# A change to a kernel

A Trainium2 kernel in Tile. Each change is traced through the code before it is run; then its result is given, and at the end why.

## The inputs

The reference program's inputs, by name, type and shape:

~~~text
x: float32 [8, 256, 512]
pos_BxS: int32 [8, 256]
cond_2048: float32 [8, 512]
mask_1x1xSxS_ff0: float32 [1, 1, 256, 256]
L0_cond_ln1_w: float32 [512]
L0_cond_ln1_tw: float32 [512, 512]
L0_cond_ln2_w: float32 [512]
L0_cond_ln2_tw: float32 [512, 512]
L0_cond_Wq: float32 [512, 512]
L0_cond_Wk: float32 [64, 512]
L0_cond_Wv: float32 [64, 512]
L0_cond_Wo: float32 [512, 512]
L0_cond_Wg: float32 [2048, 512]
L0_cond_Wu: float32 [2048, 512]
L0_cond_Wd: float32 [512, 2048]
L1_cond_Wqkv: float32 [1536, 512]
L1_cond_q_bias: float32 [512]
L1_cond_v_bias: float32 [512]
L1_cond_scale_mul_log: float32 [1, 16, 1, 1]
L1_cond_Wproj: float32 [512, 512]
L1_cond_bproj: float32 [512]
L1_cond_Wada: float32 [3072, 512]
L1_cond_bada: float32 [3072]
L1_cond_Wfc1: float32 [2048, 512]
L1_cond_bfc1: float32 [2048]
L1_cond_Wfc2: float32 [512, 2048]
L1_cond_bfc2: float32 [512]
L2_cond_W_ada: float32 [1024, 512]
L2_cond_b_ada: float32 [1024]
L2_cond_Wq: float32 [512, 512]
L2_cond_Wkd: float32 [128, 512]
L2_cond_Wku: float32 [128, 128]
L2_cond_Wvu: float32 [128, 128]
L2_cond_Wo: float32 [512, 512]
L3_cond_W1: float32 [8, 64, 256]
L3_cond_b1: float32 [8, 256]
L3_cond_W2: float32 [8, 256, 64]
L3_cond_b2: float32 [8, 64]
L3_cond_emb_W: float32 [512, 1024]
L3_cond_emb_b: float32 [1024]
L3_cond_ln_g: float32 [512]
L3_cond_ln_b: float32 [512]
L3_cond_out_W: float32 [512, 512]
L3_cond_out_b: float32 [512]
~~~

## The kernel

This version passes the check below. Parts that the changes do not touch are left out, as marked.

~~~python
import math
from contextlib import ExitStack
import numpy as np
import concourse.bacc as bacc
import concourse.bass as bass
import concourse.tile as tile
from concourse import mybir
from concourse.bass_utils import run_bass_kernel_spmd
from concourse.masks import make_identity
F32 = mybir.dt.float32
I32 = mybir.dt.int32
AF = mybir.ActivationFunctionType
# ... lines 13 to 15 left out
P = 128
B, S, D = 8, 256, 512
NT = B * S // P
TB = S // P
KC = D // P
BIG = 3.0e38
BUFS = {"mm": 2, "turn": 2}
MASKED = -1.0e30
VEC = {}
# ... lines 25 to 56 left out
def constants():
    f32 = np.float32
    freqs = (f32(1.0) / f32(10000.0) ** (np.arange(0, 32, 2, dtype=f32) / f32(32))).astype(f32)
    ang = np.arange(S, dtype=f32)[:, None] * freqs[None, :]
    cos = np.cos(ang.astype(np.float64)).astype(f32)
    sin = np.sin(ang.astype(np.float64)).astype(f32)
# ... lines 63 to 65 left out
    hidden = ((np.abs(k - i) > 64) & (k % 64 != 0)) | (k // P > i // P)
    mask = np.where(hidden, f32(MASKED), f32(0.0))
    mask = np.concatenate([mask[:P, :P], mask[P:, :]], 1)
# ... lines 69 to 73 left out
def layout(inputs):
    a = {k: np.asarray(v) for k, v in inputs.items()}
    def t(name):
        return np.ascontiguousarray(a[name].T)
# ... lines 78 to 89 left out
    rows = {
# ... lines 91 to 124 left out
class Program:
    def __init__(self, ctx, tc, d, out):
        self.ctx, self.tc, self.nc, self.d, self.out = ctx, tc, tc.nc, d, out
        self.n = 0
    def pool(self, ctx, name, bufs=1, psum=False):
        return ctx.enter_context(
            self.tc.tile_pool(
                name=name, bufs=bufs, reuse_waits="tile", **({"space": PSUM} if psum else {})
            )
        )
    def t(self, pool, shape, tag, bufs=None, dtype=F32):
        self.n += 1
        bufs = bufs or BUFS.get(tag)
        kw = {} if bufs is None else {"bufs": bufs}
        return pool.tile(list(shape), dtype, tag=tag, name=f"{tag}_{self.n}", **kw)
    def setup(self):
        nc, d, ctx = self.nc, self.d, self.ctx
        self.const = self.pool(ctx, "const")
        self.xp = self.pool(ctx, "xp")
        self.wqkvp = self.pool(ctx, "wqkvp")
        self.wop = self.pool(ctx, "wop")
        self.wbigp = self.pool(ctx, "wbigp")
# ... lines 147 to 151 left out
        self.pos = self.t(c, [P, NT], "pos", dtype=I32)
# ... lines 153 to 155 left out
        self.ident = self.t(c, [P, P], "ident")
        make_identity(nc, self.ident)
        self.neg_half = self.t(c, [P, 32], "neg_half")
# ... lines 159 to 163 left out
        self.mod1 = self.t(c, [P, 16, B], "mod1")
# ... lines 165 to 173 left out
    def v(self, name):
        at, n = VEC[name]
        return self.vec[:, at : at + n]
# ... lines 177 to 184 left out
    def cond_rows(self, ps, w, at, cond):
        m = self.t(ps, [P, D], "mm")
        for k in range(KC):
            for i, c in enumerate(at):
                self.nc.tensor.matmul(
# ... lines 190 to 193 left out
                    stop=(k == KC - 1),
                    skip_group_check=True,
                )
        return m
# ... lines 198 to 204 stand in the diff
            self.copy(i, rows[r, :], m[r, :])
        m = self.t(ps, [P, D], "mm")
        for c in range(KC):
            nc.tensor.transpose(
                m[:, c * P : (c + 1) * P], rows[:, c * P : (c + 1) * P], self.ident
            )
        m = m.rearrange("p (c r) -> p c r", c=KC)
        return [m[:, :, 32 * i : 32 * i + B] for i in range(len(at))]
    def ada_01_load(self):
        self.ada01 = self.t(self.wbigp, [P, KC, 4096], "wbig")
# ... lines 215 to 220 stand in the diff
    def ada_1_load(self):
        for i in range(3):
# ... lines 223 to 227 left out
    def ada_1(self, pool, ps):
        nc = self.nc
        for g in range(2):
            i = ROWS.index("bgamma1") + g
            nc.sync.dma_start(
                self.gammas[32 * g : 32 * g + B, :],
                self.d["rows"][i : i + 1, :].to_broadcast([B, D]),
            )
        m = self.cond_rows(ps, self.ada01, [1024, 1024 + D], self.scondT)
# ... lines 237 to 242 stand in the diff
            mod = self.mod1[:, 4 * i : 4 * i + 4, :]
            by = b[i // 2][:, 4 * (i % 2) : 4 * (i % 2) + 4, :]
            if i < 2:
# ... lines 246 to 251 stand in the diff
        self.load(w[:, :, 1024:2048], "emb_W")
        self.ada23 = w
    def ada_23(self, pool, ps):
        nc = self.nc
        ms = self.modulation(pool, ps, self.ada23, [0, D], self.condT)
        b = self.vb("b_ada")
        nc.vector.scalar_tensor_tensor(
# ... lines 259 to 264 stand in the diff
        nc.vector.scalar_tensor_tensor(
            s[:, 0:4, :], ms[0], 1.0, b[:, 0:4, :], ALU.add, ALU.add
        )
        nc.vector.tensor_tensor(s[:, 4:8, :], ms[1], b[:, 4:8, :], ALU.add)
        nc.vector.tensor_tensor(self.mod3[:, 0:4, :], s[:, 0:4, :], self.vb("ln_g"), ALU.mult)
        nc.vector.tensor_tensor(self.mod3[:, 4:8, :], s[:, 0:4, :], self.vb("ln_b"), ALU.mult)
# ... lines 271 to 296 stand in the diff
                self.nc.vector.tensor_copy(out, in_)
            else:
                self.nc.vector.tensor_scalar(out, in_, scale, None, ALU.mult)
        elif scale is None:
            self.nc.scalar.copy(out, in_)
        else:
            self.nc.scalar.activation(out, in_, AF.Copy, scale=scale)
    def modulated(self, i, out, in_, scale, shift):
        if shift is None:
            self.copy(i, out, in_, scale)
        elif i % 2 == 0:
# ... lines 308 to 314 stand in the diff
            m = self.t(ps, [P, 512], tag)
            for c in range(fit):
                for j, r in enumerate(rows):
                    self.nc.tensor.transpose(
                        m[:, c * per + j * P : c * per + (j + 1) * P],
                        r[:, (c0 + c) * P : (c0 + c + 1) * P],
                        self.ident,
                    )
            for c in range(fit):
                for b in range(per // S):
                    evacuate(
                        c0 + c + b,
                        hT[:, c0 + c, b * S : (b + 1) * S],
                        m[:, c * per + b * S : c * per + (b + 1) * S],
# ... lines 329 to 334 stand in the diff
            try:
                next(steps)
            except StopIteration as end:
                return end.value
# ... lines 339 to 357 stand in the diff
        a = self.t(pool, [P, D], "rope_a", 2)
        b = self.t(pool, [P, D], "rope_b", 2)
        def halves(t):
            return t[:, :w].rearrange("p (h t e) -> p h t e", t=2, e=half)
        def spread(t, s):
            return t[:, s, :].unsqueeze(1).to_broadcast([P, heads, half])
        q, av, bv = halves(in_), halves(a), halves(b)
        for s in range(2):
# ... lines 366 to 373 stand in the diff
        wide = [n * P for n in key_tiles]
# ... lines 375 to 388 stand in the diff
            rows = P // hd
            for j0 in range(0, 4, rows):
                for q in range(TB):
                    for j in range(j0, j0 + rows):
# ... lines 393 to 398 left out
        def softmax(s):
            tot = self.t(pool, [P, 4, TB], "tot", 3)
            inv = self.t(pool, [P, 4, TB], "inv", 3)
# ... lines 402 to 408 stand in the diff
                        low, s[j].rearrange("p (q k) -> p q k", q=TB), AX.X, ALU.max, negate=True
                    )
                for q in range(TB):
                    cols = slice(at[q], at[q] + wide[q])
# ... lines 413 to 419 left out
                    nc.scalar.activation(
                        p[:, cols], src[:, cols], AF.Exp, bias=low[:, q : q + 1], scale=sign,
                        accum_out=tot[:, j, q : q + 1],
                    )
                ps_.append(p)
# ... lines 425 to 443 stand in the diff
            for n, (k, q) in enumerate(pairs):
                nc.tensor.transpose(
                    m[:, n * P : (n + 1) * P],
# ... lines 447 to 455 stand in the diff
                for k in range(TB):
                    mine = [n for n, (kk, q) in enumerate(pairs) if kk == k]
                    q0 = pairs[mine[0]][1]
                    for i in range(per):
                        j = c * per + i
                        nc.tensor.matmul(
                            o[i * hd : (i + 1) * hd, c * S + q0 * P : (c + 1) * S],
                            value(got[b][1], g, j, k),
                            pT[j][:, mine[0] * P : (mine[-1] + 1) * P],
                            start=(k == 0),
# ... lines 466 to 513 stand in the diff
            self.inv_freq.unsqueeze(1).to_broadcast(shape),
# ... lines 515 to 521 stand in the diff
        def less(out, k, c):
            nc.vector.scalar_tensor_tensor(out, k, -c, ang, ALU.mult, ALU.add)
# ... lines 524 to 530 stand in the diff
            (low, LOW[0]), (high, HIGH[3]), (low, LOW[1]), (high, HIGH[4]), (low, LOW[2]),
            (high, HIGH[5]),
        ):
            less(ang, k, c)
        fold = rounded(ang, 2 * math.pi)
# ... lines 536 to 548 stand in the diff
            pool = self.pool(ctx, "a0")
            ps = self.pool(ctx, "a0ps", psum=True)
            for i in range(TB):
# ... lines 552 to 556 left out
            wo = self.t(self.wop, [P, KC, D], "wo")
            self.load(wo, "wo0T")
            for i in range(TB, 2 * TB):
                self.load_x(i)
# ... lines 561 to 575 stand in the diff
                    cs = cos[:, i, 0:1, :].to_broadcast([P, 2, 32])
# ... lines 577 to 589 stand in the diff
                    nc.scalar.copy(v[:, t, :], kv[:, 64:128])
                    kr = self.t(pool, [P, 2, 64], "kr", 2)
# ... lines 592 to 598 stand in the diff
                        nc.tensor.transpose(
                            m[:, c * P : (c + 1) * P], qr[:, c * P : (c + 1) * P], self.ident
                        )
                    self.copy(
                        t, qT[:, :, tok], m.rearrange("p (c q) -> p c q", c=KC), 0.125
                    )
# ... lines 605 to 618 stand in the diff
                    return (
                        lambda q: qT[rows, c, q * P : (q + 1) * P],
                        lambda n: kT[rows, 0:n],
                    )
                got[b] = (scores, v)
            def finish(b, ctxT):
# ... lines 625 to 636 stand in the diff
        views = []
        for i, name in enumerate(names):
            n = self.d[name].shape[0] // P
            view = flat[:, 8192 * i : 8192 * (i + 1)].rearrange("p (k f) -> p k f", k=n)
            self.load(view, name)
            views.append(view)
        self.big = views
    def mlp(self, ps, n_tiles, width, unit, down, h, finish):
        nc = self.nc
        ahead = h(0)
        for c in range(NT // n_tiles):
            hT = ahead
# ... lines 649 to 656 left out
            last = None
            for i in range(n):
# ... lines 659 to 661 left out
                last = a
                if i == 1 and c + 1 < NT // n_tiles:
                    ahead = h(c + 1)
# ... lines 665 to 667 left out
    def layer0_mlp(self):
        nc = self.nc
        with ExitStack() as ctx:
# ... lines 671 to 676 left out
            def h(c):
                return self.h(
                    pool, ps, "tr", range(4 * c, 4 * c + 4), 1e-6, self.mod0, 4, None, rms=True,
                    bufs=2,
                )
            def unit(hT, i):
                cols = slice(i * P, (i + 1) * P)
# ... lines 684 to 692 left out
            def finish(i, o):
                nc.vector.tensor_tensor(self.x[i], self.x[i], o, ALU.add)
# ... lines 695 to 700 left out
    def gamma(self, pool, ps, tag, b, g, pick_tag="pick", pick_bufs=1):
        rows = slice(32 * g, 32 * g + B)
        pick = self.t(pool, [64, P], pick_tag, pick_bufs)[rows, :]
        self.nc.vector.tensor_copy(
            pick, self.ident[rows, 32 * g + b : 32 * g + b + 1].to_broadcast([B, P])
        )
        m = self.t(ps, [P, 512], tag)
        self.nc.tensor.matmul(m, pick, self.gammas[rows, :], start=True, stop=True)
        t = self.t(pool, [P, D], "gamma", 1)
        self.nc.scalar.copy(t, m)
        return t
    def gated(self, pool, x, o, bias, gamma, tag="y", bufs=2):
        nc = self.nc
        y = self.t(pool, [P, D], tag, bufs)
        nc.vector.tensor_tensor(y, o, bias, ALU.add)
        nc.gpsimd.tensor_tensor(y, y, gamma, ALU.mult)
        nc.gpsimd.tensor_tensor(x, x, y, ALU.add)
    def layer1_attention(self):
        nc, d = self.nc, self.d
        with ExitStack() as ctx:
            pool = self.pool(ctx, "a1")
            ps = self.pool(ctx, "a1ps", psum=True)
            w, wo = self.w1qkv, self.w1o
            q_bias = self.row(pool, "q_bias")
            bproj = self.row(pool, "bproj")
            bias = self.t(pool, [P, TB * S], "bias")
# ... lines 727 to 731 left out
            nc.sync.dma_start(sm, d["sm_log"].to_broadcast([P, 16]))
            nc.vector.tensor_scalar(sm, sm, float(np.log(np.float32(100.0))), None, ALU.min)
            nc.scalar.activation(sm, sm, AF.Exp)
            self.load_big("wfc1T", "wfc2T")
            def heads(t):
# ... lines 737 to 768 stand in the diff
                    nc.gpsimd.tensor_tensor(ss, ss, self.neg_half, ALU.pow)
                    nc.gpsimd.tensor_tensor(ss[:, 0:16], ss[:, 0:16], sm, ALU.mult)
# ... lines 771 to 790 stand in the diff
                        lambda q: qT[rows, g, q * P : (q + 1) * P],
                        lambda n: kT[rows, g, 0:n],
# ... lines 793 to 810 stand in the diff
        with ExitStack() as ctx:
            pool = self.pool(ctx, "m1")
            ps = self.pool(ctx, "m1ps", psum=True)
# ... lines 814 to 830 left out
            def finish(i, o):
                b, t = divmod(i, TB)
                if t == 0:
                    gammas[b] = self.gamma(pool, ps, "tr", b, 1)
                self.gated(pool, self.x[i], o, bfc2, gammas[b])
# ... lines 836 to 844 left out
    def layer2(self):
        nc, d = self.nc, self.d
        with ExitStack() as ctx:
            pool = self.pool(ctx, "a2")
            ps = self.pool(ctx, "a2ps", psum=True)
            w, wo = self.w2, self.w2o
# ... lines 851 to 854 left out
            mask = self.t(pool, [P, 384], "mask")
            nc.sync.dma_start(mask, d["mask2"])
            self.load_layer3()
            def project(b, got):
                hT = yield from self.h_steps(
                    pool, ps, "mm", [TB * b, TB * b + 1], 1e-5, self.mod2, 0, 4
# ... lines 861 to 882 stand in the diff
                    )
                    ka, kb = self.rope(pool, kv, cs, sn, 4, 16)
                    nc.scalar.copy(v[:, t, :], kv[:, 128:256])
# ... lines 886 to 892 stand in the diff
                        nc.tensor.transpose(
                            m[:, c * P : (c + 1) * P], qr[:, c * P : (c + 1) * P], self.ident
                        )
                    self.copy(
                        t, qT[:, :, tok], m.rearrange("p (c q) -> p c q", c=KC),
                        1.0 / math.sqrt(32.0),
                    )
# ... lines 900 to 906 stand in the diff
                        lambda q: qT[rows, g, q * P : (q + 1) * P],
                        lambda n: kT[rows, 0:n],
                    )
                got[b] = (scores, v)
            def finish(b, ctxT):
# ... lines 912 to 925 stand in the diff
        self.w3a = w[:, 0:1024].rearrange("p (c f) -> p c f", c=4)
        self.nc.sync.dma_start(self.w3a, self.d["w1"])
# ... lines 928 to 934 left out
    def layer3(self):
        nc = self.nc
        n_tiles = 4
        n_chunks = NT // n_tiles
        b1 = self.v("b1")
        b2 = self.v("b2")
        with ExitStack() as ctx:
            pool = self.pool(ctx, "l3")
            ps = self.pool(ctx, "l3ps", psum=True)
            out_b = self.row(pool, "out_b")
            def turned(c):
                xT = self.t(pool, [P, KC, n_tiles * P], "xT", 1)
                rows = [self.x[n_tiles * c + t] for t in range(n_tiles)]
                self.feature_major(
                    ps, "turn", rows, xT, lambda i, out, in_, k, b: self.copy(i, out, in_)
                )
                return xT
            def hidden(xT, k):
                got = [[], []]
                for f in range(2):
                    ms = [self.t(ps, [P, 512], "h", 4) for _ in range(2)]
                    for j in range(2):
                        rows = slice(64 * j, 64 * j + 64)
                        nc.tensor.matmul(
                            ms[j], self.w3a[rows, k, f * P : (f + 1) * P], xT[rows, k, :],
                            start=True, stop=True,
                        )
                    for j in range(2):
                        e = 2 * k + j
                        g = self.t(pool, [P, 512], "g", 10)
                        nc.scalar.activation(
                            g, ms[j], AF.Gelu, bias=b1[:, 2 * e + f : 2 * e + f + 1]
                        )
                        got[j].append(g)
                return got
            def projected(yT, k, g):
                m = self.t(ps, [P, 512], "yT", 1)
                for f in range(2):
                    for j in range(2):
                        nc.tensor.matmul(
                            m[64 * j : 64 * j + 64, :], self.w3b[:, 2 * k + j, f, :], g[j][f],
# ... lines 976 to 992 stand in the diff
                    m = self.t(ps, [P, 512], "turn")
                    for k in range(KC):
                        nc.tensor.transpose(
                            m[:, k * P : (k + 1) * P], yT[:, k, t * P : (t + 1) * P], self.ident
# ... lines 997 to 1004 stand in the diff
                def evacuate(i, out, in_, k, b):
                    at = b0 + b
                    nc.scalar.activation(
                        out, in_, AF.Silu,
                        bias=self.mod3[:, 4 + k, at : at + 1],
                        scale=self.mod3[:, k, at : at + 1],
                    )
                self.feature_major(ps, "turn", rows, sT, evacuate)
                def out(t):
                    i = n_tiles * c + t
                    o = self.t(ps, [P, 512], "o", 1)
                    self.product(
# ... lines 1017 to 1030 stand in the diff
        self.setup()
        self.layer0_attention()
        self.layer0_mlp()
# ... lines 1034 to 1053 left out
~~~

## The check

Each version is built for the chip and then run in the instruction-level simulator with its race detector on. The run must end, and the outputs must be finite and agree with the reference within bounds. A version can fail by a data race, a semaphore race, a deadlock, NaN or inf, wrong values, a read of memory that it has not written, or a refusal by the build. The simulator fills memory that was never written with NaN and refuses most reads of bytes that still belong to an earlier tile. Tile gives a tile its slot at its first write; tiles of one tag take their slots in the order in which the code first writes them, while other ready work may be reordered; a deadlock over slots is found when the kernel is built. The race detector takes semaphore waits and drains, with what follows from them, as order. Queue order serves between TensorE's matmuls and transposes, except in the row-tile case below; on another engine it does not order a compute instruction's write after an earlier compute instruction's read, whatever the distance. It also counts as data races, when nothing orders them, two engines on one PSUM bank and 32-partition quadrant, reads included; two matmuls from different row tiles of one tiling mode into one bank and quadrant; and two Pool instructions in which different Q7 cores both read or both write the same 16 partitions, the cores being counted from each operand's start partition. A wait on an engine's compute instruction covers its earlier compute instructions. Most reads of SBUF or PSUM bytes last written under another tensor's name are refused, padding included.

## Change 1, to the kernel above

~~~diff
--- before.py
+++ after.py
@@ -198,7 +198,7 @@
     def modulation(self, pool, ps, w, at, cond):
         nc = self.nc
         m = self.cond_rows(ps, w, at, cond)
-        rows = self.t(pool, [P, D], "p", 6)
+        rows = self.t(pool, [P, D], "p", 8)
         nc.gpsimd.memset(rows, 0.0)
         for i in range(len(at)):
             r = slice(32 * i, 32 * i + B)
@@ -215,6 +215,7 @@
         self.load(self.ada01[:, :, 0:512], "tw1T")
     def ada_0(self, pool, ps, i):
         (m,) = self.modulation(pool, ps, self.ada01, [512 * i], self.condT)
+        yield 3.9
         self.nc.vector.scalar_tensor_tensor(
             self.mod0[:, 4 * i : 4 * i + 4, :], m, 1.0, self.vb(f"ln{i + 1}_w"), ALU.add, ALU.mult
         )
@@ -237,6 +238,7 @@
         for g in range(2):
             r = slice(32 * g, 32 * g + B)
             nc.vector.tensor_tensor(self.gammas[r, :], m[r, :], self.gammas[r, :], ALU.add)
+        yield 3.6
         b = (self.vb("bscale"), self.vb("bshift"))
         ms = self.modulation(pool, ps, self.ada01, [2048 + i * D for i in range(4)], self.scondT)
         for i, m in enumerate(ms):
@@ -246,6 +248,7 @@
                 nc.vector.scalar_tensor_tensor(mod, m, 1.0, by, ALU.add, ALU.add)
             else:
                 nc.vector.tensor_tensor(mod, m, by, ALU.add)
+        yield 4.5
     def ada_23_load(self):
         w = self.t(self.wbigp, [P, KC, 4096], "wbig")
         self.load(w[:, :, 0:1024], "wada2T")
@@ -259,6 +262,7 @@
             self.mod2[:, 0:4, :], ms[0], 1.0, b[:, 0:4, :], ALU.add, ALU.add
         )
         nc.vector.tensor_tensor(self.mod2[:, 4:8, :], ms[1], b[:, 4:8, :], ALU.add)
+        yield 4.0
         ms = self.modulation(pool, ps, self.ada23, [2 * D, 3 * D], self.scondT)
         b = self.vb("emb_b")
         s = self.t(self.const, [P, 8, B], "eo")
@@ -271,26 +275,35 @@
         nc.vector.tensor_tensor(
             self.mod3[:, 4:8, :], self.mod3[:, 4:8, :], s[:, 4:8, :], ALU.add
         )
-    def normed(self, pool, x, eps, rms=False, bufs=4):
-        nc = self.nc
-        st = self.t(pool, [P, 6], "st", 3)
-        mv = self.t(pool, [P, 2], "mv", 3)
-        r = self.t(pool, [P, 1], "r", 3)
-        n = self.t(pool, [P, D], "n", bufs)
-        nc.vector.bn_stats(st, x)
-        nc.vector.bn_aggr(mv, st)
+        yield 4.0
+    def normed(self, pool, xs, eps, rms=False, bufs=4):
+        nc = self.nc
+        n = len(xs)
+        mv = self.t(pool, [P, n, 2], "mv", 2)
+        r = self.t(pool, [P, n], "r", 2)
+        for i, x in enumerate(xs):
+            st = self.t(pool, [P, 6], "st", 3)
+            nc.vector.bn_stats(st, x)
+            nc.vector.bn_aggr(mv[:, i, :], st)
+        mean, var = mv[:, :, 0], mv[:, :, 1]
         if rms:
-            nc.vector.scalar_tensor_tensor(
-                r, mv[:, 0:1], mv[:, 0:1], mv[:, 1:2], ALU.mult, ALU.add
-            )
+            nc.vector.tensor_tensor(r, mean, mean, ALU.mult)
+            nc.vector.tensor_tensor(r, r, var, ALU.add)
             nc.gpsimd.tensor_scalar(r, r, eps, None, ALU.add)
-            nc.gpsimd.tensor_tensor(r, r, self.neg_half[:, 0:1], ALU.pow)
-            nc.gpsimd.tensor_scalar(n, x, r, None, ALU.mult)
         else:
-            nc.gpsimd.tensor_scalar(r, mv[:, 1:2], eps, None, ALU.add)
-            nc.gpsimd.tensor_tensor(r, r, self.neg_half[:, 0:1], ALU.pow)
-            nc.gpsimd.tensor_scalar(n, x, mv[:, 0:1], r, ALU.subtract, ALU.mult)
-        return n
+            nc.gpsimd.tensor_scalar(r, var, eps, None, ALU.add)
+        nc.gpsimd.tensor_tensor(r, r, self.neg_half[:, 0:n], ALU.pow)
+        rows = []
+        for i, x in enumerate(xs):
+            y = self.t(pool, [P, D], "n", bufs)
+            if rms:
+                nc.vector.tensor_scalar(y, x, r[:, i : i + 1], None, ALU.mult)
+            else:
+                nc.vector.tensor_scalar(
+                    y, x, mv[:, i, 0:1], r[:, i : i + 1], ALU.subtract, ALU.mult
+                )
+            rows.append(y)
+        return rows
     def copy(self, i, out, in_, scale=None):
         if i % 2 == 0:
             if scale is None:
@@ -308,7 +321,10 @@
             self.nc.vector.tensor_scalar(out, in_, scale, shift, ALU.mult, ALU.add)
         else:
             self.nc.scalar.activation(out, in_, AF.Identity, bias=shift, scale=scale)
-    def feature_major(self, ps, tag, rows, hT, evacuate):
+    def feature_major(self, *args):
+        for _ in self.feature_major_steps(*args):
+            pass
+    def feature_major_steps(self, ps, tag, rows, hT, evacuate):
         per = min(len(rows) * P, 512)
         fit = 512 // per
         for c0 in range(0, KC, fit):
@@ -329,6 +345,7 @@
                         c0 + c,
                         b,
                     )
+            yield 0.43
     def h(self, *args, **kw):
         steps = self.h_steps(*args, **kw)
         while True:
@@ -339,19 +356,24 @@
     def h_steps(self, pool, ps, tag, tiles, eps, mod, scale_at, shift_at, rms=False, bufs=1,
                 n_bufs=None):
         n_bufs = n_bufs or len(tiles)
-        rows = [self.normed(pool, self.x[i], eps, rms, n_bufs) for i in tiles]
-        yield
+        rows = self.normed(pool, [self.x[i] for i in tiles], eps, rms, n_bufs)
+        yield None
         hT = self.t(pool, [P, KC, len(tiles) * P], "hT", bufs)
         b0 = tiles[0] // TB
         def evacuate(i, out, in_, c, b):
             scale = mod[:, scale_at + c, b0 + b : b0 + b + 1]
             shift = None if shift_at is None else mod[:, shift_at + c, b0 + b : b0 + b + 1]
             self.modulated(i, out, in_, scale, shift)
-        self.feature_major(ps, tag, rows, hT, evacuate)
+        yield from self.feature_major_steps(ps, tag, rows, hT, evacuate)
         return hT
-    def product(self, out, lhsT, rhs, n=KC):
+    def product(self, *args):
+        for _ in self.product_steps(*args):
+            pass
+    def product_steps(self, out, lhsT, rhs, n=KC):
         for k in range(n):
             self.nc.tensor.matmul(out, lhsT(k), rhs(k), start=(k == 0), stop=(k == n - 1))
+            if k % 2 == 1:
+                yield 2 * 0.853 * out.shape[-1] / 512
     def rope(self, pool, in_, cos, sin, heads, half):
         nc = self.nc
         w = heads * 2 * half
@@ -366,8 +388,8 @@
             nc.vector.tensor_tensor(av[:, :, s, :], q[:, :, s, :], spread(cos, s), ALU.mult)
             nc.vector.tensor_tensor(bv[:, :, s, :], q[:, :, 1 - s, :], spread(sin, s), ALU.mult)
         return a[:, :w], b[:, :w]
-    def attend(self, pool, ps, n_groups, hd, project, value, finish, key_tiles=(2, 2), biased=None,
-               offset=None):
+    def attend(self, pool, ps, n_groups, hd, project, value, finish, work, key_tiles=(2, 2),
+               biased=None, offset=None, extra=None, scaled_by_act=()):
         nc = self.nc
         per = P // hd
         nch = 4 // per
@@ -375,14 +397,25 @@
         at = [0, wide[0]]
         total = sum(wide)
         pairs = [(k, q) for k in range(TB) for q in range(TB) if k < key_tiles[q]]
-        back, got = [], {}
-        ctx = {}
-        def some(n):
-            while n > 0 and back:
-                if next(back[0], back) is back:
-                    back.pop(0)
-                else:
-                    n -= 1
+        queue, got, ctx = [], {}, {}
+        credit = 0.0
+        def some(us):
+            nonlocal credit
+            credit += us
+            while credit > 0 and queue:
+                try:
+                    did = next(queue[0])
+                except StopIteration:
+                    queue.pop(0)
+                    continue
+                if did is not None:
+                    credit -= did
+                elif us < 1e6:
+                    break
+        def rest():
+            nonlocal credit
+            some(1e9)
+            credit = 0.0
         def scored(b, g):
             lhs_rhs = [got[b][0](g, j) for j in range(4)]
             s = [self.t(ps, [P, 512], "sc", 4) for _ in range(4)]
@@ -402,7 +435,7 @@
             lows = self.t(pool, [P, 4, TB], "low", 3)
             ps_ = []
             for j in range(4):
-                p = self.t(pool, [P, total], "p", 6)
+                p = self.t(pool, [P, total], "p", 8)
                 low = lows[:, j, :]
                 if biased is None:
                     nc.vector.tensor_reduce(
@@ -425,19 +458,13 @@
                 if j % 2 == 1:
                     nc.vector.reciprocal(inv[:, j - 1 : j + 1, :], tot[:, j - 1 : j + 1, :])
                     for i in (j - 1, j):
-                        by = inv[:, i, :]
-                        if i % 2 == 0 and wide[0] == wide[1]:
-                            view = ps_[i].rearrange("p (q k) -> p q k", q=TB)
-                            nc.gpsimd.tensor_tensor(
-                                view, view, by.unsqueeze(2).to_broadcast([P, TB, wide[0]]),
-                                ALU.mult,
-                            )
-                            continue
                         for q in range(TB):
-                            cols = slice(at[q], at[q] + wide[q])
-                            nc.vector.tensor_scalar(
-                                ps_[i][:, cols], ps_[i][:, cols], by[:, q : q + 1], None, ALU.mult
-                            )
+                            y = ps_[i][:, at[q] : at[q] + wide[q]]
+                            by = inv[:, i, q : q + 1]
+                            if i in scaled_by_act:
+                                nc.scalar.activation(y, y, AF.Copy, scale=by)
+                            else:
+                                nc.vector.tensor_scalar(y, y, by, None, ALU.mult)
             return ps_
         def turned(j, p):
             m = self.t(ps, [P, 512], "pT", 2)
@@ -447,9 +474,7 @@
                     p[:, at[q] + k * P : at[q] + (k + 1) * P],
                     self.ident,
                 )
-            pT = self.t(pool, [P, total], "pTs", 4)
-            self.copy(j, pT, m[:, :total])
-            return pT
+            self.copy(j, p, m[:, :total])
         def weighted(b, g, pT):
             o = self.t(ps, [P, 512], "mm")
             for c in range(nch):
@@ -466,48 +491,58 @@
                             stop=(k == TB - 1),
                             skip_group_check=True,
                         )
-            out = ctx[b][:, g * nch : (g + 1) * nch, :]
+            out = self.t(pool, [P, nch, S], "ctxT", n_groups * 3 // 2)
             in_ = o[:, : nch * S].rearrange("p (c q) -> p c q", c=nch)
             if offset is None:
                 self.copy(g, out, in_)
             else:
                 self.modulated(g, out, in_, 1.0, offset[:, g : g + 1])
-        back.append(project(0, got))
-        some(1000)
-        back.append(project(1, got))
+            ctx.setdefault(b, []).append(out)
+        def outcome(b):
+            tiles = ctx.pop(b)
+            return finish(b, lambda k, t: tiles[k // nch][:, k % nch, t * P : (t + 1) * P])
+        queue.append(project(0, got))
+        rest()
         last = None
         for i in range(B * n_groups + 1):
+            ahead = None
             if i < B * n_groups:
                 b, g = divmod(i, n_groups)
                 if g == 0:
-                    some(1000)
-                    ctx[b] = self.t(pool, [P, KC, S], "ctxT", 1)
+                    rest()
+                    todo = work[1] if b > 0 else 0.0
+                    if b + 1 < B:
+                        queue.append(project(b + 1, got))
+                        todo += work[0]
+                    if extra is not None and extra(b) is not None:
+                        more, us = extra(b)
+                        queue.append(more)
+                        todo += us
+                    quantum = todo / (3 * n_groups)
                 ahead = (b, g, softmax(scored(b, g)))
-                if g > 0:
-                    some(1)
+            if last is None:
+                some(3 * quantum)
             else:
-                ahead = None
-            if last is not None:
-                b, g, ps_ = last
-                pT = []
+                b, g, pT = last
                 for j in range(4):
-                    pT.append(turned(j, ps_[j]))
-                    some(16 // n_groups // 4 if j % 2 == 0 else 1)
+                    turned(j, pT[j])
+                    if j % 2 == 1:
+                        some(quantum)
                 weighted(b, g, pT)
-                some(1)
                 if g == n_groups - 1:
-                    back.append(finish(b, ctx.pop(b)))
+                    queue.insert(0, outcome(b))
                     got.pop(b)
-                    if b + 2 < B:
-                        back.append(project(b + 2, got))
+                some(quantum)
             last = ahead
-        some(1000)
-    def angles(self, pool, tmp):
-        nc = self.nc
-        shape = [P, NT, 32]
-        pos = self.t(tmp, [P, NT], "posf")
-        nc.vector.tensor_copy(pos, self.pos)
-        ang = self.t(tmp, shape, "p", 6)
+        rest()
+    def angles(self, tmp, cos, sin, tiles):
+        nc = self.nc
+        n = tiles.stop - tiles.start
+        shape = [P, n, 32]
+        cos, sin = cos[:, tiles], sin[:, tiles]
+        pos = self.t(tmp, [P, n], "posf")
+        nc.vector.tensor_copy(pos, self.pos[:, tiles])
+        ang = self.t(tmp, [P, NT, 32], "p", 8)[:, 0:n]
         nc.vector.tensor_tensor(
             ang,
             pos.unsqueeze(2).to_broadcast(shape),
@@ -515,7 +550,7 @@
             ALU.mult,
         )
         def rounded(of, period):
-            k = self.t(tmp, shape, "p", 6)
+            k = self.t(tmp, [P, NT, 32], "p", 8)[:, 0:n]
             nc.vector.tensor_scalar(k, of, 1.0 / period, ROUND, ALU.mult, ALU.add)
             nc.vector.tensor_scalar(k, k, ROUND, None, ALU.subtract)
             return k
@@ -524,7 +559,7 @@
         high = rounded(ang, PERIOD)
         for c in HIGH[:3]:
             less(ang, high, c)
-        rest = self.t(tmp, shape, "p", 6)
+        rest = self.t(tmp, [P, NT, 32], "p", 8)[:, 0:n]
         less(rest, high, sum(HIGH[3:]))
         low = rounded(rest, 2 * math.pi)
         for k, c in (
@@ -536,13 +571,10 @@
         less(ang, fold, LOW[0])
         less(ang, fold, LOW[1] + LOW[2])
         nc.vector.tensor_scalar(ang, ang, PI_BELOW, -PI_BELOW, ALU.min, ALU.max)
-        cos = self.t(pool, [P, NT, 1, 32], "cos0")
-        sin = self.t(pool, [P, NT, 2, 32], "sin0")
         nc.scalar.activation(sin[:, :, 1, :], ang, AF.Sin)
         nc.scalar.activation(sin[:, :, 0, :], ang, AF.Sin, scale=-1.0)
         nc.scalar.activation(rest, ang, AF.Abs)
         nc.scalar.activation(cos[:, :, 0, :], rest, AF.Sin, bias=self.half_pi, scale=-1.0)
-        return cos, sin
     def layer0_attention(self):
         nc = self.nc
         with ExitStack() as ctx:
@@ -561,15 +593,20 @@
             self.ada_1_load()
             for i in range(2 * TB, NT):
                 self.load_x(i)
-            cos, sin = self.angles(pool, pool)
-            self.ada_0(pool, ps, 0)
+            cos = self.t(pool, [P, NT, 1, 32], "cos0")
+            sin = self.t(pool, [P, NT, 2, 32], "sin0")
+            self.angles(pool, cos, sin, slice(0, TB))
+            for _ in self.ada_0(pool, ps, 0):
+                pass
             def project(b, got):
                 hT = yield from self.h_steps(
                     pool, ps, "mm", [TB * b, TB * b + 1], 1e-6, self.mod0, 0, None, rms=True
                 )
                 qT = self.t(pool, [P, KC, S], "qT", 2)
                 kT = self.t(pool, [P, S], "kT", 2)
-                v = self.t(pool, [P, TB, 64], "v", 2)
+                v = self.t(pool, [P, TB, 64], "v", 3)
+                if b == 0:
+                    self.angles(pool, cos, sin, slice(TB, NT))
                 turn = []
                 for t in range(TB):
                     i = TB * b + t
@@ -577,13 +614,14 @@
                     sn = sin[:, i, :, :]
                     tok = slice(t * P, (t + 1) * P)
                     q = self.t(ps, [P, 512], "mm")
-                    self.product(q, lambda k: hT[:, k, tok], lambda k: w[:, k, 0:512])
+                    yield from self.product_steps(
+                        q, lambda k: hT[:, k, tok], lambda k: w[:, k, 0:512]
+                    )
                     qa, qb = self.rope(pool, q, cs, sn, 8, 32)
                     qr = self.t(pool, [P, D], "qr", 2)
                     nc.gpsimd.tensor_tensor(qr, qa, qb, ALU.add)
-                    yield
                     kv = self.t(ps, [P, 512], "mm")
-                    self.product(
+                    yield from self.product_steps(
                         kv[:, 0:128], lambda k: hT[:, k, tok], lambda k: w[:, k, 512:640]
                     )
                     ka, kb = self.rope(pool, kv, cs, sn, 1, 32)
@@ -592,7 +630,6 @@
                     for s in range(2):
                         nc.gpsimd.tensor_tensor(kr[:, s, :], ka, kb, ALU.add)
                     turn.append((t, tok, qr, kr))
-                    yield
                 for t, tok, qr, kr in turn:
                     m = self.t(ps, [P, 512], "mm")
                     for c in range(KC):
@@ -605,14 +642,7 @@
                     m = self.t(ps, [P, 512], "mm")
                     nc.tensor.transpose(m[:, :P], kr.rearrange("p s e -> p (s e)"), self.ident)
                     self.copy(t + 1, kT[:, tok], m[:, :P])
-                    yield
-                if b == 0:
-                    self.ada_1(pool, ps)
-                    self.ada_0(pool, ps, 1)
-                    self.ada_23_load()
-                if b == 1:
-                    self.ada_23(pool, ps)
-                    self.load_big("wgT", "wuT")
+                    yield 0.53
                 def scores(g, j):
                     c, i = divmod(4 * g + j, 2)
                     rows = slice(64 * i, 64 * i + 64)
@@ -625,12 +655,22 @@
                 for t in range(TB):
                     x = self.x[TB * b + t]
                     o = self.t(ps, [P, 512], "mm")
-                    self.product(
-                        o, lambda k: ctxT[:, k, t * P : (t + 1) * P], lambda k: wo[:, k, :]
+                    yield from self.product_steps(
+                        o, lambda k: ctxT(k, t), lambda k: wo[:, k, :]
                     )
                     nc.vector.tensor_tensor(x, x, o, ALU.add)
-                    yield
-            self.attend(pool, ps, 2, 64, project, lambda v, g, j, k: v[:, k, :], finish)
+            def conditions(b):
+                if b == 0:
+                    yield from self.ada_1(pool, ps)
+                    yield from self.ada_0(pool, ps, 1)
+                    self.ada_23_load()
+                else:
+                    yield from self.ada_23(pool, ps)
+                    self.load_big("wgT", "wuT")
+            self.attend(
+                pool, ps, 2, 64, project, lambda v, g, j, k: v[:, k, :], finish, (10.5, 6.8),
+                extra=lambda b: {0: (conditions(0), 12.0), 2: (conditions(2), 8.0)}.get(b),
+            )
     def load_big(self, *names):
         w = self.t(self.wbigp, [P, KC, 4096], "wbig")
         flat = w.rearrange("p k f -> p (k f)")
@@ -737,32 +777,41 @@
                 return t.rearrange("p (h e) -> p h e", e=32)
             def project(b, got):
                 hT = yield from self.h_steps(
-                    pool, ps, "mm", [TB * b, TB * b + 1], 1e-6, self.mod1, 0, 8, n_bufs=3
+                    pool, ps, "mm", [TB * b, TB * b + 1], 1e-6, self.mod1, 0, 8, n_bufs=4
                 )
                 qT = self.t(pool, [P, KC, S], "qT", 2)
                 kT = self.t(pool, [P, KC, S], "kT", 2)
-                v = self.t(pool, [P, TB, D], "v", 2)
-                turn = []
+                def part(t, i):
+                    m = self.t(ps, [P, 512], "mm")
+                    yield from self.product_steps(
+                        m,
+                        lambda k: hT[:, k, t * P : (t + 1) * P],
+                        lambda k: w[:, k, i * D : (i + 1) * D],
+                    )
+                    return m
+                def turned(t, y, yT, at):
+                    m = self.t(ps, [P, 512], "mm")
+                    for c in range(KC):
+                        nc.tensor.transpose(
+                            m[:, c * P : (c + 1) * P], y[:, c * P : (c + 1) * P], self.ident
+                        )
+                    self.copy(
+                        t + at, yT[:, :, t * P : (t + 1) * P],
+                        m.rearrange("p (c q) -> p c q", c=KC),
+                    )
+                ready = []
                 for t in range(TB):
-                    tok = slice(t * P, (t + 1) * P)
-                    def part(i):
-                        m = self.t(ps, [P, 512], "mm")
-                        self.product(
-                            m, lambda k: hT[:, k, tok], lambda k: w[:, k, i * D : (i + 1) * D]
-                        )
-                        return m
                     ss = self.t(pool, [P, 32], "ss", 2)
-                    sq = self.t(pool, [P, D], "n", 3)
-                    q = part(0)
-                    qs = self.t(pool, [P, D], "qs", 2)
+                    q = yield from part(t, 0)
+                    qs = self.t(pool, [P, D], "qk", 4)
                     nc.vector.tensor_tensor(qs, q, q_bias, ALU.add)
+                    sq = self.t(pool, [P, D], "n", 4)
                     nc.scalar.activation(sq, qs, AF.Square)
                     nc.vector.tensor_reduce(ss[:, 0:16], heads(sq), AX.X, ALU.add)
-                    yield
-                    k_ = part(1)
-                    ks = self.t(pool, [P, D], "ks", 2)
+                    k_ = yield from part(t, 1)
+                    ks = self.t(pool, [P, D], "qk", 4)
                     nc.scalar.copy(ks, k_)
-                    sq = self.t(pool, [P, D], "n", 3)
+                    sq = self.t(pool, [P, D], "n", 4)
                     nc.scalar.activation(sq, ks, AF.Square)
                     nc.vector.tensor_reduce(ss[:, 16:32], heads(sq), AX.X, ALU.add)
                     nc.gpsimd.tensor_scalar(ss, ss, 1e-24, None, ALU.max)
@@ -771,20 +820,20 @@
                     for y, at in ((qs, 0), (ks, 16)):
                         by = ss[:, at : at + 16].unsqueeze(2).to_broadcast([P, 16, 32])
                         nc.gpsimd.tensor_tensor(heads(y), heads(y), by, ALU.mult)
-                    yield
-                    vp = part(2)
+                    ready.append((qs, ks))
+                v = self.t(pool, [P, TB, D], "v", 2)
+                for t in range(TB):
+                    vp = yield from part(t, 2)
                     self.copy(t, v[:, t, :], vp)
-                    turn.append((t, tok, qs, ks))
-                    yield
-                for t, tok, qs, ks in turn:
-                    for y, yT, at in ((qs, qT, 0), (ks, kT, 1)):
-                        m = self.t(ps, [P, 512], "mm")
-                        for c in range(KC):
-                            nc.tensor.transpose(
-                                m[:, c * P : (c + 1) * P], y[:, c * P : (c + 1) * P], self.ident
-                            )
-                        self.copy(t + at, yT[:, :, tok], m.rearrange("p (c q) -> p c q", c=KC))
-                        yield
+                    if t == 0:
+                        turned(0, ready[0][0], qT, 0)
+                        yield 0.43
+                        turned(0, ready[0][1], kT, 1)
+                        yield 0.43
+                turned(1, ready[1][0], qT, 0)
+                yield 0.43
+                turned(1, ready[1][1], kT, 1)
+                yield 0.43
                 def scores(g, j):
                     rows = slice(32 * j, 32 * j + 32)
                     return (
@@ -793,18 +842,19 @@
                     )
                 got[b] = (scores, v)
             def finish(b, ctxT):
-                gamma = self.gamma(pool, ps, "mm", b, 0, "n", 3)
+                gamma = self.gamma(pool, ps, "mm", b, 0, "n", 4)
+                yield 0.85
                 for t in range(TB):
                     o = self.t(ps, [P, 512], "mm")
-                    self.product(
-                        o, lambda k: ctxT[:, k, t * P : (t + 1) * P], lambda k: wo[:, k, :]
-                    )
-                    self.gated(pool, self.x[TB * b + t], o, bproj, gamma, "n", 3)
-                    yield
+                    yield from self.product_steps(
+                        o, lambda k: ctxT(k, t), lambda k: wo[:, k, :]
+                    )
+                    self.gated(pool, self.x[TB * b + t], o, bproj, gamma, "n", 4)
             def value(v, g, j, k):
                 return v[:, k, (4 * g + j) * 32 : (4 * g + j + 1) * 32]
             self.attend(
-                pool, ps, 4, 32, project, value, finish, biased=bias, offset=self.v("v_bias")
+                pool, ps, 4, 32, project, value, finish, (23.0, 7.7), biased=bias,
+                offset=self.v("v_bias"),
             )
     def layer1_mlp(self):
         nc = self.nc
@@ -861,22 +911,24 @@
                 )
                 qT = self.t(pool, [P, KC, S], "qT", 2)
                 kT = self.t(pool, [P, S], "kT", 2)
-                v = self.t(pool, [P, TB, P], "v", 2)
+                v = self.t(pool, [P, TB, P], "v", 3)
                 m = self.t(ps, [P, 512], "mm")
-                self.product(m[:, :S], lambda k: w[:, k, 512:640], lambda k: hT[:, k, :])
+                yield from self.product_steps(
+                    m[:, :S], lambda k: w[:, k, 512:640], lambda k: hT[:, k, :]
+                )
                 cT = self.t(pool, [P, S], "cT", 2)
                 nc.scalar.copy(cT, m[:, :S])
-                yield
                 turn = []
                 for t in range(TB):
                     cs, sn = rope[:, t, 0, :, :], rope[:, t, 1, :, :]
                     tok = slice(t * P, (t + 1) * P)
                     q = self.t(ps, [P, 512], "mm")
-                    self.product(q, lambda k: hT[:, k, tok], lambda k: w[:, k, 0:512])
+                    yield from self.product_steps(
+                        q, lambda k: hT[:, k, tok], lambda k: w[:, k, 0:512]
+                    )
                     qa, qb = self.rope(pool, q, cs, sn, 16, 16)
                     qr = self.t(pool, [P, D], "qr", 2)
                     nc.gpsimd.tensor_tensor(qr, qa, qb, ALU.add)
-                    yield
                     kv = self.t(ps, [P, 512], "mm")
                     nc.tensor.matmul(
                         kv[:, 0:256], cT[:, tok], w[:, 0, 640:896], start=True, stop=True
@@ -886,7 +938,7 @@
                     kr = self.t(pool, [P, P], "kr", 2)
                     nc.gpsimd.tensor_tensor(kr, ka, kb, ALU.add)
                     turn.append((t, tok, qr, kr))
-                    yield
+                    yield 0.43
                 for t, tok, qr, kr in turn:
                     m = self.t(ps, [P, 512], "mm")
                     for c in range(KC):
@@ -900,7 +952,7 @@
                     m = self.t(ps, [P, 512], "mm")
                     nc.tensor.transpose(m[:, :P], kr, self.ident)
                     self.copy(t + 1, kT[:, tok], m[:, :P])
-                    yield
+                    yield 0.53
                 def scores(g, j):
                     rows = slice(32 * j, 32 * j + 32)
                     return (
@@ -912,14 +964,13 @@
                 for t in range(TB):
                     x = self.x[TB * b + t]
                     o = self.t(ps, [P, 512], "mm")
-                    self.product(
-                        o, lambda k: ctxT[:, k, t * P : (t + 1) * P], lambda k: wo[:, k, :]
+                    yield from self.product_steps(
+                        o, lambda k: ctxT(k, t), lambda k: wo[:, k, :]
                     )
                     nc.vector.tensor_tensor(x, x, o, ALU.add)
-                    yield
             self.attend(
                 pool, ps, 4, 32, project, lambda v, g, j, k: v[:, k, j * 32 : (j + 1) * 32],
-                finish, key_tiles=(1, 2), biased=mask,
+                finish, (11.3, 6.8), key_tiles=(1, 2), biased=mask, scaled_by_act=(3,),
             )
     def load_layer3(self):
         w = self.t(self.wbigp, [P, KC, 4096], "wbig").rearrange("p k f -> p (k f)")
@@ -976,17 +1027,6 @@
                             start=(f == 0), stop=(f == 1), skip_group_check=True,
                         )
                 nc.vector.tensor_scalar(yT[:, k, :], m, b2[:, k : k + 1], None, ALU.add)
-            def experts(xT, between):
-                yT = self.t(pool, [P, KC, n_tiles * P], "yT", 1)
-                last = hidden(xT, 0)
-                for k in range(1, 4):
-                    ahead = hidden(xT, k)
-                    projected(yT, k - 1, last)
-                    between(k - 1)
-                    last = ahead
-                projected(yT, 3, last)
-                between(3)
-                return yT
             def back(yT):
                 ys = []
                 for t in range(n_tiles):
@@ -997,8 +1037,8 @@
                         )
                     y = self.t(pool, [P, D], "y", n_tiles)
                     self.copy(t, y, m)
-                    ys.append(self.normed(pool, y, 1e-5))
-                return ys
+                    ys.append(y)
+                return self.normed(pool, ys, 1e-5)
             def styled(c, rows):
                 sT = self.t(pool, [P, KC, n_tiles * P], "sT", 1)
                 b0 = c * n_tiles // TB
@@ -1017,14 +1057,35 @@
                         o, lambda k: sT[:, k, t * P : (t + 1) * P], lambda k: self.w3o[:, k, :]
                     )
                     z = self.t(pool, [P, D], "z", 3)
-                    nc.vector.tensor_tensor(z, o, out_b, ALU.add)
-                    nc.gpsimd.tensor_tensor(z, z, self.x[i], ALU.add)
+                    nc.vector.tensor_tensor(z, o, self.x[i], ALU.add)
                     nc.sync.dma_start(self.out[i * P : (i + 1) * P, :], z)
                 return out
-            out = lambda t: None
+            rows, out = None, None
             for c in range(n_chunks):
                 xT = turned(c)
-                out = styled(c, back(experts(xT, out)))
+                for t in range(n_tiles):
+                    x = self.x[n_tiles * c + t]
+                    nc.gpsimd.tensor_tensor(x, x, out_b, ALU.add)
+                yT = self.t(pool, [P, KC, n_tiles * P], "yT", 1)
+                g0 = hidden(xT, 0)
+                g1 = hidden(xT, 1)
+                projected(yT, 0, g0)
+                if rows is not None:
+                    out = styled(c - 1, rows)
+                g2 = hidden(xT, 2)
+                projected(yT, 1, g1)
+                if out is not None:
+                    out(0)
+                    out(1)
+                g3 = hidden(xT, 3)
+                projected(yT, 2, g2)
+                if out is not None:
+                    out(2)
+                projected(yT, 3, g3)
+                if out is not None:
+                    out(3)
+                rows = back(yT)
+            out = styled(n_chunks - 1, rows)
             for t in range(n_tiles):
                 out(t)
     def run(self):
~~~

### Trace

1. The hunks, in order.
- `modulation`: tag `p` goes from 6 to 8 slots. `ada_0`, `ada_1`, `ada_23` gain yields carrying costs, so they become generators.
- `normed`: takes a list of tiles. `mv` is [P,n,2], `r` is [P,n], and the scale moves from Pool to Vector.
- `feature_major`, `product`: step generators with costs. `h_steps`: yields None once.
- `attend`: work is metered by `credit`. `p` has 8 slots, the softmax scaling moves to Vector or ScalarE, and tag `pTs` is gone because `turned` copies back into `p`. `ctxT` becomes one tile per group with `n_groups * 3 // 2` slots.
- `angles`: takes a tile range and still uses `p` tiles.
- `layer0_attention`: `v` has 3 slots, and the `ada_*` work moves to `conditions(b)`, passed as `extra`.
- Layer 1: tag `qk` with 4 slots, `n` with 4, a new order of parts. Layer 2: stepped products, `v` with 3 slots, `scaled_by_act=(3,)`.
- Layer 3: `styled` and `out` of chunk c-1 run inside chunk c, and `out_b` is added into `self.x` on Pool.

2. `normed` operands. Every `len(tiles)` printed is 2 or 4, so `self.neg_half[:, 0:n]` lies inside [P,32]. `mv[:, i, :]` is written by `bn_aggr` for each i before `mean` and `var` are read. `r[:, i : i + 1]` and `mv[:, i, 0:1]` are [P,1] scalars, which the Vector engine accepts. In layer 3, `self.normed(pool, ys, 1e-5)` gets the default of 4 slots for 4 rows. This hunk closes on those shapes.

3. Generator plumbing. Does any caller drop the work by calling a generator without iterating it? The first `ada_0` is drained by `for _ in self.ada_0(pool, ps, 0)`, and the others by `yield from` in `conditions`. `extra(b)` is called twice, but its first set of generators is never started, so nothing is emitted twice. No fault here.

4. Lifetime of `p` in `attend`. Before, `turned` read `p` and wrote a separate `pTs`, so the transposes ended the life of `p`. Now `self.copy(j, p, m[:, :total])` writes the transposed weights into `p`, and `weighted` reads them through `pT[j][:, mine[0] * P : (mine[-1] + 1) * P]`. A `p` tile is therefore held until the group's `weighted` matmuls finish. In the loop, `ahead = (b, g, softmax(scored(b, g)))` claims four tiles for the next group before the previous group is turned. Group i and group i+1 together hold 4 + 4 = 8 slots, which is all of them.

5. Question: can something claim a ninth `p` tile between `softmax` of i+1 and `weighted` of i? `some(quantum)` runs after j = 1 and j = 3, in exactly that window. `modulation` does `rows = self.t(pool, [P, D], "p", 8)` followed by `nc.gpsimd.memset(rows, 0.0)`. In layer 0 it uses the same `pool`, handed over by `self.ada_1(pool, ps)`. Whether it falls in the window depends on the credit, which is fixed arithmetic at trace time.

6. Running the credit for layer 0, n_groups = 2.
- i = 0, b = 0, g = 0: `rest()` leaves `credit = 0.0`. `todo` = 0 + 10.5 (project 1) + 12.0 (conditions 0) = 22.5, and `quantum` = 22.5 / 6 = 3.75. The queue is [project(1), conditions(0)]. Softmax claims p0..p3. `last is None`, so `some(11.25)` runs: project(1) emits `normed` and yields None, which breaks out with credit 11.25.
- i = 1, g = 1: no `rest()`. Softmax claims p4..p7. Then `turned(0)`, `turned(1)`, and `some(3.75)` raises credit to 15.0.
- project(1) now costs: `feature_major_steps` with per = 256 and fit = 2 gives 2 × 0.43 = 0.86. Each t gives 2 × 1.706 for q and 2 × 0.4265 for kv, 4.265 in all, so 8.53 for two. The final turns give 2 × 0.53 = 1.06. The sum is 10.45, leaving credit 4.55.
- StopIteration pops project(1), and the loop goes on because credit > 0. conditions(0) runs `ada_1` up to `yield 3.6`, leaving 0.95. That is still positive, so the next segment runs: `ms = self.modulation(pool, ps, self.ada01, ...)`. Only its `yield 4.5` drives credit to -3.55.

So `modulation` is emitted after `turned(1)` of group 0, with p0..p7 claimed and `weighted(0, 0)` not yet emitted.

7. Could `rows` get a slot anyway? p0..p3 are free only after `weighted(0, 0)` reads all four. p4..p7 are free only after `weighted(0, 1)`, which is later still. The `p` tiles of `angles` and of `ada_0` came earlier in the tag's order and cannot supply a ninth slot. The memset of `rows` therefore waits for `weighted(0, 0)`.

8. Could `weighted(0, 0)` go ahead of it? Its `o = self.t(ps, [P, 512], "mm")` follows two `mm` tiles of `modulation`: the `cond_rows` result M1 and the transpose target M2. Tag `mm` has 2 slots. M1 is held until `self.copy(i, rows[r, :], m[r, :])` reads it, and that write needs `rows`. M2 is first written by transposes that read `rows`. `o` must be first written after M2, because tiles of one tag are first written in code order. The cycle is: memset of `rows` → release of p0..p3 → matmuls into `o` → first write of M2 and release of M1 → `rows`. Reordering of other ready work does not break it, since every edge is a slot or data edge.

9. Does another order of `p` help? Could `rows` be written before p4..p7? They precede `rows` in code order under the same tag, so no. The cycle stands on every schedule.

10. Remaining places, briefly. PSUM in `attend` stays at `sc` 4 + `pT` 2 + `mm` 2 = 8 banks. `scaled_by_act` passes `scale=by`, a [P,1] SBUF pointer, which the Trainium skill allows for an ACTIVATE. In layer 3, `out_b` is added after `turned(c)` has emitted its reads of `self.x`, and Tile tracks that write after read. The adds into `z` then use the updated `x`. None of these is met earlier than layer 0's first batch.

11. Weighing: the slot cycle in layer 0's first batch is certain from the credit arithmetic and is found while the kernel is being scheduled, before any value is computed. The forecast is a deadlock over the `p` and `mm` slots.

Verdict before the run: it deadlocks (chance of passing: 4 in 100).

### Result

The version deadlocked.

~~~text
DeadlockException: Deadlock detected!
Tile p_140_561 (needed by I-562, InstMemset from kernel.py::202) is waiting for a slot of tag 'p' of pool 'a0' (bufs=8); all of that tag's slots are held by p_106_401, p_107_405, p_108_414, p_109_418, p_89_344, p_90_348, p_91_357, p_92_361.
Tile wbig_149_613 (needed by I-614, InstDMACopy from kernel.py::173) is waiting for a slot of tag 'wbig' of pool 'wbigp' (bufs=1); all of that tag's slots are held by wbig_30_118.
Tile wqkv_611_2516 (needed by I-2517, InstDMACopy from kernel.py::173) is waiting for a slot of tag 'wqkv' of pool 'wqkvp' (bufs=1); all of that tag's slots are held by wqkv_31_120.
Tile wo_612_2518 (needed by I-2519, InstDMACopy from kernel.py::173) is waiting for a slot of tag 'wo' of pool 'wop' (bufs=1); all of that tag's slots are held by wo_32_123.
Tile n_235_953 (needed by I-954, InstTensorScalarPtr from kernel.py::300) is waiting for a slot of tag 'n' of pool 'a0' (bufs=2); all of that tag's slots are held by n_167_681, n_168_683.
Tile r_376_1533 (needed by I-1540, InstTensorTensor from kernel.py::290) is waiting for a slot of tag 'r' of pool 'a0' (bufs=2); all of that tag's slots are held by r_232_942, r_308_1261.
Tile mv_511_2076 (needed by I-2080, InstBNStatsAggregate from kernel.py::287) is waiting for a slot of tag 'mv' of pool 'a0' (bufs=2); all of that tag's slots are held by mv_375_1532, mv_443_1804.
Tile sc_189_762 (needed by I-766, InstMatmult from kernel.py::427) is waiting for a slot of tag 'sc' of pool 'a0ps' (bufs=4); all of that tag's slots are held by sc_150_616, sc_151_617, sc_152_618, sc_153_619.
If the tiles on a line above must be live at the same time, raise bufs= for their tag or give some of them another tag.
  line 1112, in kernel: nc = make(arrays)
  line 1106, in make: with tile.TileContext(nc) as tc:
~~~

## Trying a fix

Steps 6 to 8 found this: p_140_561, the memset at line 202, is `rows` of `modulation`, and the eight holders are two groups' weights. Moving `rows` to tag `n` serves every call: `project` has finished with its `n` tiles before `conditions` starts.

~~~diff
--- before.py
+++ after.py
@@ -199,5 +199,5 @@
         nc = self.nc
         m = self.cond_rows(ps, w, at, cond)
-        rows = self.t(pool, [P, D], "p", 8)
+        rows = self.t(pool, [P, D], "n", 2)
         nc.gpsimd.memset(rows, 0.0)
         for i in range(len(at)):
~~~

`rows` now waits only for `n` tiles whose transposes precede it in the code, so M1 and M2 drain and `o` gets its `mm` slot. Tag `n` has two slots of the same shape in a0, so no space is added. The risks are faults that the build never reached: generators suspended with an `mm` tile open, where recounting finds no cycle, the new order of layers 1 and 3, and a race in left-out lines. Chance of passing: 77 in 100.

The patched version passed the check.

The run confirms that with `rows` on tag `n` the build ends and the outputs hold; the patched version was not run on a chip. It cures the fault for the check and keeps the whole change. What it gives up is independence: `modulation` and `normed` now share two `n` slots, so one can wait for the other's transposes. The suspended generators, the new orders and the left-out lines passed together; no hunk was tested alone.

## Why change 1 failed

The deciding rule is stated with the check: tiles of one tag are first written in code order. It puts `o` of `weighted` behind `modulation`'s transpose target, and so behind `rows`.

Before the change `rows` also used `p`. But `ada_1`, the second `ada_0` and `ada_23` ran inside `project(0)` and `project(1)`, which `some(1000)` drained before any softmax, so no group's weights were held.

On a chip. The build stops while the instructions are being ordered, so no program exists and nothing reaches a chip.

The trace in hindsight. The forecast was right, and the patched version, which changes only the tag and slot count of `rows`, bears out the slot count of step 4 and steps 5 and 6. The credit recounts exactly: 0.86 + 8.53 + 1.06 = 10.45, then 4.55, 0.95 and -3.55. Continuing the count, 0.20 emits `ada_0`'s `modulation` before `weighted(0, 0)`, and 0.05 after it emits the `wbig_149` load before `sc_150`, as the names show.

Step 7, "free only after `weighted(0, 0)` reads all four", is false, and so is step 4 where it holds each `p` tile "until the group's `weighted` matmuls finish": each `p` tile is released by its own last use, and one slot would do. All those matmuls write `o`, so the cycle holds. Step 8, "every edge is a slot or data edge", omits that `o` after M2 is first-write order within `mm`. Its "two `mm` tiles of `modulation`" counts short: `ada_0` at credit 0.20 puts two more before `o`, which leaves the cycle as it is. The message prints no `mm` line, so that edge comes from the code and the rule.

To carry over. When background work is interleaved into a pipelined loop, count for each tag it shares with the loop the slots held at the insertion point. If all are held, check whether every release needs a first write that is ordered behind the inserted work, as that of a later tile under another shared tag is.
